# A change to a kernel

A Trainium2 kernel in Tile for eight cores. Each change is traced through the code before it is run; then its result is given, and at the end why.

## The inputs

From the reference program:

~~~python
kernel_name = 'mk_decoder_preln_d2_seqx_r8_e65f01'
~~~

The reference program's inputs, by name, type and shape, before any split over the cores:

~~~text
x: bfloat16 [16, 128, 128]
ctx_1024: bfloat16 [16, 128, 128]
L0_attn_q_heads: bfloat16 [128, 128]
L0_attn_k_heads: bfloat16 [128, 128]
L0_attn_v_heads: bfloat16 [128, 128]
L0_attn_output_proj: bfloat16 [128, 128]
L0_xattn_Wq: bfloat16 [128, 512]
L0_xattn_Wk: bfloat16 [128, 512]
L0_xattn_Wv: bfloat16 [128, 512]
L0_xattn_Wo: bfloat16 [512, 128]
L0_xattn_bo: bfloat16 [128]
L0_ffn_weight: bfloat16 [128, 128]
L1_attn_Wqkv: bfloat16 [384, 128]
L1_attn_Wout: bfloat16 [128, 128]
L1_xattn_Q: bfloat16 [128, 16, 64]
L1_xattn_K: bfloat16 [128, 16, 64]
L1_xattn_V: bfloat16 [128, 16, 64]
L1_xattn_O: bfloat16 [128, 16, 64]
L1_ffn_gate_w: bfloat16 [128, 8]
L1_ffn_gate_b: bfloat16 [8]
L1_ffn_expert_w: bfloat16 [8, 128, 128]
L1_ffn_expert_b: bfloat16 [8, 128]
~~~

## The kernel

This version passes the check below.

~~~python
import math
from concourse import mybir
import concourse.bass as bass
from concourse.libnrt import PhysicalAddress, get_dma_mask_from_physical, logical_to_physical_core_id
CORES = ("core_a", "core_b", "hbm")
BF = mybir.dt.bfloat16
F32 = mybir.dt.float32
I32 = mybir.dt.int32
ALU = mybir.AluOpType
ACTF = mybir.ActivationFunctionType
AX = mybir.AxisListType
ET = mybir.EngineType
P = 128
MAGIC = 12582912.0
BIG = 3.0e38
NENG = 8
NEG = -1.0e30
R_LO, R_HI = math.exp(-80.0), math.exp(60.0)
def input_shard_spec():
    return {
        "x": (CORES, None, None),
        "ctx_1024": (CORES, None, None),
    }
LAT = {"PE": 0.20, "ACT": 0.20, "DVE": 0.14, "POOL": 0.09, "DMA": 0.0}
SAME = {"PE": 0.0, "ACT": 0.14, "DVE": 0.13, "POOL": 0.10, "DMA": 0.0}
class Buf:
    def __init__(self, cls, shape, dt=F32):
        self.cls, self.shape, self.dt = cls, shape, dt
        self.t = None
        self.users = 0
        self.release = 0.0
        self.bank = None
        self.last = {}
    def __getitem__(self, k):
        return self.t[k]
class Op:
    __slots__ = ("alts", "fn", "deps", "succ", "bufs", "prio", "fin", "eng", "idx", "start", "chain")
class Plan:
    def __init__(self, pools, quota):
        self.pools, self.quota = pools, quota
        self.ops, self.W, self.R = [], {}, {}
        self.now = False
        self.chain = 2
        self.bonus = [1.5, 0.0, 1.0]
        self.rot = 0
    @staticmethod
    def _split(k):
        b, p = k if isinstance(k, tuple) else (k, None)
        return (b if isinstance(b, str) else id(b)), p
    def alloc(self, buf, bank):
        buf.bank = bank
        buf.t = self.pools[bank].tile(buf.shape, buf.dt, name=f"bank{bank}")
    def op(self, alts, fn, r=(), w=(), bufs=()):
        if self.now:
            for b in bufs:
                if b.t is None:
                    self.alloc(b, self.rot % len(self.pools))
                    self.rot += 1
            fn(alts[0][0])
            return
        o = Op()
        o.alts, o.fn, o.bufs, o.deps, o.succ, o.fin = alts, fn, bufs, set(), [], None
        o.idx, o.chain = len(self.ops), self.chain
        for k in r:
            b, p = self._split(k)
            for q, x in self.W.get(b, ()):
                if p is None or q is None or p == q:
                    o.deps.add(x)
        for k in w:
            b, p = self._split(k)
            for q, x in self.W.get(b, []) + self.R.get(b, []):
                if p is None or q is None or p == q:
                    o.deps.add(x)
        for k in r:
            b, p = self._split(k)
            self.R.setdefault(b, []).append((p, o))
        for k in w:
            b, p = self._split(k)
            self.W.setdefault(b, []).append((p, o))
        o.deps.discard(o)
        for d in o.deps:
            d.succ.append(o)
        for b in bufs:
            b.users += 1
        self.ops.append(o)
    def run(self, t0):
        ops = self.ops
        for o in reversed(ops):
            dur = min(d for _, d in o.alts)
            e = o.alts[0][0]
            tail = max(((SAME[e] if s.alts[0][0] == e else LAT[e]) + s.prio for s in o.succ), default=0.0)
            o.prio = dur + tail
        for o in ops:
            o.prio += self.bonus[o.chain]
        eng = dict(t0)
        free = [0.0] * len(self.pools)
        active = []
        left = {o: len(o.deps) for o in ops}
        ready = [o for o in ops if not left[o]]
        order = []
        n = len(ops)
        while len(order) < n:
            best = {}
            for o in ready:
                new = [b for b in o.bufs if b.bank is None]
                tb = 0.0
                if new:
                    fr = sorted(f for f in free if f is not None)
                    if len(fr) < len(new):
                        continue
                    tb = fr[len(new) - 1]
                    cls = new[0].cls
                    mine = [b for b in active if b.cls == cls]
                    need = len(mine) + len(new) - self.quota[cls]
                    if need > 0:
                        rel = sorted(b.release for b in mine if b.users == 0)
                        if len(rel) < need:
                            continue
                        tb = max(tb, rel[need - 1])
                for e, d in o.alts:
                    st = 0.0 if e == "DMA" else max(eng[e], tb)
                    for x in o.deps:
                        lat = SAME[e] if x.eng == e else LAT[x.eng]
                        st = max(st, x.fin + lat)
                    for b in o.bufs:
                        for q, f in b.last.items():
                            if q != e:
                                st = max(st, f + LAT[q])
                    best.setdefault(e, []).append((st, o, d, st + d))
            ends = {}
            for e, c in best.items():
                for st, o, d, en in c:
                    if o not in ends or en < ends[o][0]:
                        ends[o] = (en, e)
            pick = None
            for e, c in best.items():
                c = [x for x in c if ends[x[1]][1] == e]
                if not c:
                    continue
                first = min(c, key=lambda x: (x[0], -x[1].prio))
                while True:
                    better = [x for x in c if x[1].prio > first[1].prio and x[0] < first[0] + 0.7 * first[2]
                              and x[0] + 1e-9 >= first[0] and x is not first]
                    if not better:
                        break
                    first = max(better, key=lambda x: x[1].prio)
                    break
                if pick is None or first[0] < pick[0]:
                    pick = (first[0], first[1], e, first[2])
            if pick is None:
                raise RuntimeError("no instruction can be placed")
            st, o, e, d = pick
            o.eng, o.start, o.fin = e, st, st + d
            eng[e] = st + d
            new = [b for b in o.bufs if b.bank is None]
            for b in new:
                k = min((i for i in range(len(free)) if free[i] is not None), key=lambda i: free[i])
                free[k] = None
                for a in [a for a in active if a.bank == k and a.users == 0]:
                    active.remove(a)
                self.alloc(b, k)
                active.append(b)
            o.fn(e)
            for b in o.bufs:
                b.last[e] = o.fin
                if b.cls == "x":
                    continue
                b.users -= 1
                b.release = max(b.release, o.fin + 0.1)
                if b.users == 0:
                    free[b.bank] = b.release
            order.append(o)
            ready.remove(o)
            for s in o.succ:
                left[s] -= 1
                if not left[s]:
                    ready.append(s)
        return max(o.fin for o in ops)
def dve(n, rate=1.04, ptr=0):
    return 0.065 + n * rate * 1e-3 + 0.06 * ptr
def act(n, ptr=0):
    return 0.051 + n * 0.833e-3 + 0.093 * ptr
def pe(*ns):
    return sum(max(0.03, 0.84e-3 * n) for n in ns)
def target(arm):
    phys_of = [logical_to_physical_core_id(i, arm.node_id_4, trn_type="TRN2") for i in range(128)]
    me = phys_of[arm.logical]
    dst = phys_of[arm.logical - arm.logical % 8]
    mask = get_dma_mask_from_physical(me, dst)
    eng = [e for e in range(16) if mask >> e & 1][:NENG]
    return PhysicalAddress.from_phys(dst), sum(1 << e for e in eng)
def kernel(tc, ins, outs):
    nc = tc.nc
    out = outs[0]
    every = [nc.dram_tensor(f"every{s}", [8, P, P], BF) for s in range(2)]
    from contextlib import ExitStack
    with ExitStack() as es:
        cp = es.enter_context(tc.sbuf_pool(name="const", bufs=1))
        fp = es.enter_context(tc.sbuf_pool(name="safe", bufs=2))
        xpool = es.enter_context(tc.tile_pool(name="xps", bufs=1, space=bass.MemoryType.PSUM))
        pools = [es.enter_context(tc.tile_pool(name=f"psb{i}", bufs=1, space=bass.MemoryType.PSUM)) for i in range(6)]
        es.enter_context(tc.manual_schedule())
        cnt, S = [0], None
        def ct(name, shape, dt=BF):
            if S is not None and S.now:
                return fp.tile(shape, dt, name=f"safe_{name}")
            cnt[0] += 1
            return cp.tile(shape, dt, name=f"{name}_{cnt[0]}")
        S = Plan(pools, {0: 4, 1: 4, 2: 2})
        op = S.op
        CPY = {"ACT": nc.scalar.copy, "DVE": nc.vector.tensor_copy}
        nc.scalar.preload_act_table_set("natural_log_exp_and_others")
        def load(name, eng, ap, shape, at):
            t = ct(name, shape)
            eng.dma_start(out=t[:], in_=ap)
            op([("DMA", 0.0)], lambda e: None, w=[t], r=[])
            S.ops[-1].alts = [("DMA", 0.0)]
            S.ops[-1].start = at
            arrive[S.ops[-1]] = at
            return t
        arrive = {}
        x_in = load("x_in", nc.sync, ins["x"][:, :, :].rearrange("b t d -> t b d"), [P, 2, P], 2.5)
        w0 = {}
        w0["q"] = load("w0q", nc.scalar, ins["L0_attn_q_heads"][:, :], [P, P], 2.9)
        w0["k"] = load("w0k", nc.sync, ins["L0_attn_k_heads"][:, :], [P, P], 3.0)
        w0["v"] = load("w0v", nc.scalar, ins["L0_attn_v_heads"][:, :], [P, P], 3.4)
        w0["o"] = load("w0o", nc.sync, ins["L0_attn_output_proj"][:, :], [P, P], 3.6)
        def loadT(name, ap, shape, at):
            t = ct(name, shape)
            nc.sync.dma_start_transpose(out=t[:], in_=ap)
            op([("DMA", 0.0)], lambda e: None, w=[t])
            arrive[S.ops[-1]] = at
            return t
        ctxT = loadT("ctxT", ins["ctx_1024"][:, :, :].rearrange("b t d -> (b t) d"), [P, 2 * P], 4.2)
        xk0 = load("xk0", nc.sync, ins["L0_xattn_Wk"][:, :], [P, 512], 4.6)
        wqT0 = loadT("wqT0", ins["L0_xattn_Wq"][:, :], [P, 4, P], 5.5)
        xv0 = load("xv0", nc.sync, ins["L0_xattn_Wv"][:, :], [P, 512], 6.0)
        wfr = loadT("wfr", ins["L0_ffn_weight"][:, :], [P, P], 6.8)
        xo0 = load("xo0", nc.sync, ins["L0_xattn_Wo"][:, :].rearrange("(c p) o -> p c o", p=P), [P, 4, P], 7.4)
        w1T = loadT("w1T", ins["L1_attn_Wqkv"][:, :], [P, 3 * P], 8.2)
        xk1 = load("xk1", nc.sync, ins["L1_xattn_K"][:, :, :].rearrange("d h a -> d (h a)"), [P, 1024], 9.0)
        w1oT = loadT("w1oT", ins["L1_attn_Wout"][:, :], [P, P], 9.8)
        xv1 = load("xv1", nc.sync, ins["L1_xattn_V"][:, :, :].rearrange("d h a -> d (h a)"), [P, 1024], 10.6)
        wqT1 = loadT("wqT1", ins["L1_xattn_Q"][:, :, :].rearrange("d h a -> d (h a)"), [P, 8, P], 12.0)
        gw = load("gw", nc.sync, ins["L1_ffn_gate_w"][:, :], [P, 8], 12.4)
        woT1 = loadT("woT1", ins["L1_xattn_O"][:, :, :].rearrange("d h a -> d (h a)"), [P, 8, P], 14.0)
        ew = load("ew", nc.sync, ins["L1_ffn_expert_w"][:, :, :].rearrange("e d o -> d e o"), [P, 8, P], 15.0)
        ident = ct("ident", [P, P])
        mask = ct("mask", [P, 4, P])
        ones = ct("ones", [P, P])
        onesf = ct("onesf", [P, P], F32)
        mhalf = ct("mhalf", [P, 1], F32)
        half = ct("half", [P, 1], F32)
        wq_m = [ct(f"wqm{l}", [P, 4, P]) for l in range(2)]
        bo_pad = ct("bo_pad", [P, P])
        gb_pad = ct("gb_pad", [P, 8])
        eb_pad = ct("eb_pad", [P, P])
        st_t = [ct(f"st{s}", [P, 9], F32) for s in range(2)]
        vp = {(l, s): ct(f"vp{l}{s}", [P, 16, 9]) for l in range(2) for s in range(2)}
        vx = {(l, s): ct(f"vx{l}{s}", [P, 8 + 8 * l, 65]) for l in range(2) for s in range(2)}
        wtb = [ct(f"wtb{s}", [P, P]) for s in range(2)]
        rs_all = ct("rs_all", [P, 2, 56], F32)
        def setup(eng, d, w, fn, r=()):
            op([(eng, d)], lambda e: fn(), w=w, r=r)
        def f_ident():
            nc.gpsimd.memset(ident[:], 0.0)
            nc.gpsimd.affine_select(out=ident[:], in_=ident[:], pattern=[[-1, P]],
                                    compare_op=ALU.not_equal, fill=1.0, base=0, channel_multiplier=1)
        def f_mask():
            nc.gpsimd.memset(mask[:], BIG)
            nc.gpsimd.affine_select(out=mask[:], in_=mask[:], pattern=[[0, 4], [1, P]],
                                    compare_op=ALU.is_ge, fill=0.0, base=0, channel_multiplier=-1)
        def f_st():
            nc.vector.memset(mhalf[:], -0.5)
            nc.vector.memset(half[:], 0.5)
            for s in range(2):
                nc.vector.memset(st_t[s][:, 6:8], 0.0)
                nc.vector.memset(st_t[s][:, 8:9], 128.0 * 1e-5)
        setup("POOL", 0.5, [ident], f_ident)
        setup("DVE", 0.3, [mhalf, half, st_t[0], st_t[1]], f_st)
        setup("DVE", 0.27, [(wq_m[0], 9)], lambda: nc.vector.memset(wq_m[0][:], 0.0))
        setup("POOL", 0.45, [(wq_m[1], 9)], lambda: nc.gpsimd.memset(wq_m[1][:], 0.0))
        setup("POOL", 1.05, [mask], f_mask)
        for l in range(2):
            for s in range(2):
                setup("POOL", 0.15, [(vp[l, s], 1)], lambda t=vp[l, s]: nc.gpsimd.memset(t[:], 1.0))
                setup("POOL", 0.1, [(vx[l, s], 99)], lambda t=vx[l, s]: nc.gpsimd.memset(t[:, :, 64:65], 1.0))
        setup("DVE", 0.2, [ones], lambda: nc.vector.memset(ones[:], 1.0))
        setup("POOL", 0.2, [onesf], lambda: nc.gpsimd.memset(onesf[:], 1.0))
        setup("POOL", 0.15, [bo_pad], lambda: nc.gpsimd.memset(bo_pad[:], 0.0))
        setup("POOL", 0.1, [gb_pad], lambda: nc.gpsimd.memset(gb_pad[:], 0.0))
        setup("POOL", 0.15, [eb_pad], lambda: nc.gpsimd.memset(eb_pad[:], 0.0))
        for s in range(2):
            setup("POOL", 0.15, [wtb[s]], lambda s=s: nc.gpsimd.memset(wtb[s][:], 0.0))
        def late_load(t, ap_out, ap_in):
            op([("SP", 0.6)], lambda e: nc.sync.dma_start(out=ap_out, in_=ap_in), w=[t])
            op([("DMA", 2.2)], lambda e: None, w=[t])
        LAT["SP"] = SAME["SP"] = 0.0
        late_load(bo_pad, bo_pad[0:1, :], ins["L0_xattn_bo"][:].unsqueeze(0))
        late_load(gb_pad, gb_pad[0:1, :], ins["L1_ffn_gate_b"][:].unsqueeze(0))
        late_load(eb_pad, eb_pad[0:8, :], ins["L1_ffn_expert_b"][:, :])
        xb = [Buf("x", [P, P]) for s in range(2)]
        for s in range(2):
            xb[s].t = xpool.tile([P, P], F32, name=f"x_ps{s}")
            xb[s].bank = -1
        x_ps = [xb[s].t[:] for s in range(2)]
        def init_x(s):
            nc.tensor.matmul(x_ps[s], ident[:], x_in[:, s, :], start=True, stop=True, skip_group_check=True)
        for s in range(2):
            op([("PE", 0.1)], lambda e, s=s: init_x(s), r=[ident, x_in], w=[f"x{s}"], bufs=[xb[s]])
        def acc(s, pairs, r):
            def f(e):
                for a, b in pairs:
                    nc.tensor.matmul(x_ps[s], a, b, start=False, stop=True, skip_group_check=True)
            op([("PE", pe(*[128] * len(pairs)))], f, r=r, w=[f"x{s}"], bufs=[xb[s]])
        AD = lambda n, rate=1.04: [("ACT", act(n)), ("DVE", dve(n, rate))]
        DA = lambda n, rate=1.04: [("DVE", dve(n, rate)), ("ACT", act(n))]
        def copy(dst, src, n, r, w, bufs, rate=1.04):
            op(AD(n, rate), lambda e: CPY[e](dst(), src()), r=r, w=w, bufs=bufs)
        def stats(s, src, key):
            xbufs = [xb[s]] if isinstance(key, str) else []
            mv = ct("mv", [P, 2], F32)
            op([("DVE", 0.2)], lambda e: nc.vector.bn_stats(out=st_t[s][:, 0:6], in_=src), r=[key, st_t[s]], w=[(st_t[s], 1)], bufs=xbufs)
            op([("DVE", 0.08)], lambda e: nc.vector.bn_aggr(out=mv[:], in_=st_t[s][:]), r=[st_t[s]], w=[mv])
            return mv
        def power(src, expo, key):
            o = ct("pw", [P, 1], F32)
            op([("POOL", 0.505)], lambda e: nc.gpsimd.tensor_tensor(out=o[:], in0=src, in1=expo[:], op=ALU.pow), r=[key, expo], w=[o])
            return o
        def transposed(s, src, name, lo=None):
            tp = Buf(s, [P, P], BF)
            op([("PE", 0.107)], lambda e: nc.tensor.transpose(tp[:], src[:], ident[:]), r=[src, ident], w=[tp], bufs=[tp])
            o = ct(name, [P, P])
            if lo is None:
                copy(lambda: o[:], lambda: tp[:], 128, [tp], [o], [tp], 0.52)
            else:
                op([("DVE", dve(128, 0.52))], lambda e: nc.vector.tensor_scalar_max(o[:], tp[:], lo), r=[tp], w=[o], bufs=[tp])
            return o
        def norm_T(s, src=None):
            src, key = (x_ps[s], f"x{s}") if src is None else src
            mv = stats(s, src, key)
            rstd = power(mv[:, 1:2], mhalf, mv)
            xn = ct("xn", [P, P])
            op([("DVE", 0.32)], lambda e: nc.vector.tensor_scalar(
                out=xn[:], in0=src, scalar1=mv[:, 0:1], scalar2=rstd[:, 0:1], op0=ALU.subtract, op1=ALU.mult),
               r=[key, mv, rstd], w=[xn], bufs=[xb[s]] if isinstance(key, str) else [])
            return transposed(s, xn, "xnT")
        kvoT = {0: ct("kvoT0", [P, 3, P])}
        kT_w, vT_w, oT_w = {}, {}, {}
        def masked(l, src, deps, engs, bufs=()):
            for i in range(4):
                def f(e, i=i):
                    view = lambda t: t.rearrange("p (j i2 e) -> p j i2 e", j=4, i2=4)[:, :, i, :]
                    eng = nc.gpsimd.tensor_copy if e == "POOL" else CPY[e]
                    eng(view(wq_m[l][:, i, :]), view(src()))
                op(engs, f, r=deps + [(wq_m[l], 9)], w=[(wq_m[l], i)], bufs=bufs)
        def prep_attn0():
            tp = [Buf(2, [P, 2, P], BF) for _ in range(2)]
            for c, (i0, i1) in enumerate((("k", "q"), ("v", "o"))):
                def f(e, c=c, i0=i0, i1=i1):
                    nc.tensor.transpose(tp[c][:, 0, :], w0[i0][:], ident[:])
                    nc.tensor.transpose(tp[c][:, 1, :], w0[i1][:], ident[:])
                op([("PE", 0.22)], f, r=[ident, w0[i0], w0[i1]], w=[tp[c]], bufs=[tp[c]])
            masked(0, lambda: tp[0][:, 1, :], [tp[0]], [("DVE", 0.1)], [tp[0]])
            t = kvoT[0]
            op([("DVE", 0.131)], lambda e: nc.vector.tensor_copy(t[:, 0, :], tp[0][:, 0, :]), r=[tp[0]], w=[(t, 0)], bufs=[tp[0]])
            op(AD(256, 0.52), lambda e: CPY[e](t[:, 1:3, :], tp[1][:]), r=[tp[1]], w=[(t, 1)], bufs=[tp[1]])
            kT_w[0], vT_w[0], oT_w[0] = (t[:, 0, :], (t, 0)), (t[:, 1, :], (t, 1)), (t[:, 2, :], (t, 1))
        def prep_attn1():
            masked(1, lambda: w1T[:, 0:P], [w1T], [("POOL", 0.12)])
            kT_w[1], vT_w[1], oT_w[1] = (w1T[:, P:2 * P], w1T), (w1T[:, 2 * P:3 * P], w1T), (w1oT[:], w1oT)
        def project(l, s, xnT):
            ba, bb = Buf(s, [P, 2, P]), Buf(s, [P, 4, P])
            mm = nc.tensor.matmul
            kT, qT = ct("kT", [P, P]), ct("qT", [P, 4, P])
            def f_q(e, b, k, i0):
                for i in range(2):
                    mm(b[:, k + i, :], wq_m[l][:, i0 + i, :], xnT[:], start=True, stop=True)
            op([("PE", 0.107)], lambda e: mm(bb[:, 0, :], kT_w[l][0], xnT[:], start=True, stop=True),
               r=[kT_w[l][1], xnT], w=[(bb, 0)], bufs=[bb])
            op([("PE", 0.21)], lambda e: f_q(e, ba, 0, 0), r=[wq_m[l], xnT], w=[ba], bufs=[ba])
            op([("PE", 0.21)], lambda e: f_q(e, bb, 1, 2), r=[wq_m[l], xnT], w=[(bb, 1)], bufs=[bb])
            op([("PE", 0.107)], lambda e: mm(bb[:, 3, :], xnT[:], vT_w[l][0], start=True, stop=True),
               r=[vT_w[l][1], xnT], w=[(bb, 3)], bufs=[bb])
            op([("DVE", 0.198)], lambda e: nc.vector.tensor_copy(kT[:], bb[:, 0, :]), r=[(bb, 0)], w=[kT], bufs=[bb])
            op([("ACT", 0.264)], lambda e: nc.scalar.copy(qT[:, 0:2, :], ba[:]), r=[ba], w=[(qT, 0)], bufs=[ba])
            op([("DVE", 0.33)], lambda e: nc.vector.tensor_copy(qT[:, 2:4, :], bb[:, 1:3, :]), r=[(bb, 1)], w=[(qT, 1)], bufs=[bb])
            op([("DVE", 0.198)], lambda e: nc.vector.tensor_copy(vp[l, s][:, :, 0:8],
                                                                bb[:, 3, :].rearrange("p (h e) -> p h e", e=8)),
               r=[(bb, 3), (vp[l, s], 1)], w=[(vp[l, s], 2)], bufs=[bb])
            return kT, qT
        def attn(l, s, rs0):
            scale = 1.0 / math.sqrt(8.0)
            xnT = norm_T(s, (x_in[:, s, :], x_in) if l == 0 else None)
            kT, qT = project(l, s, xnT)
            pT = ct("pT", [P, 4, 4, P])
            for jp in range(2):
                sp = [Buf(s, [P, 4, P]) for _ in range(2)]
                def f_s(e, jp=jp, sp=sp):
                    for j in range(2):
                        r = slice(64 * jp + 32 * j, 64 * jp + 32 * j + 32)
                        nc.tensor.matmul(sp[j][:], kT[r, :], qT[r, :, :], start=True, stop=True)
                op([("PE", 0.5)], f_s, r=[kT, qT], w=sp, bufs=sp)
                for jj in range(2):
                    j = 2 * jp + jj
                    b = sp[jj]
                    parts = ((0, 2), (2, 4)) if j == 3 else ((0, 4),)
                    for i0, i1 in parts:
                        k = (pT, (j, i0))
                        n = i1 - i0
                        v = lambda j=j, i0=i0, i1=i1: pT[:, j, i0:i1, :]
                        op([("ACT", act(128 * n))], lambda e, v=v, b=b, i0=i0, i1=i1: nc.scalar.activation(
                            v(), b[:, i0:i1, :], ACTF.Exp, scale=scale), r=[b], w=[k], bufs=[b])
                        if l == 1:
                            op([("DVE", 0.202 * n / 4 + 0.02)], lambda e, v=v: nc.vector.tensor_scalar(
                                out=v(), in0=v(), scalar1=math.exp(10.0), scalar2=math.exp(-10.0),
                                op0=ALU.min, op1=ALU.max), r=[k], w=[k])
                        def f_m(e, v=v, n=n):
                            if e == "POOL":
                                nc.gpsimd.affine_select(out=v(), in_=v(), pattern=[[0, n], [1, P]],
                                                        compare_op=ALU.is_ge, fill=0.0, base=0, channel_multiplier=-1)
                            else:
                                nc.vector.tensor_tensor(out=v(), in0=v(), in1=mask[:, 0:n, :], op=ALU.min)
                        op([("DVE", dve(128 * n, 0.52)), ("POOL", 0.05 + 0.133 * n)], f_m, r=[k, mask], w=[k])
            av = Buf(s, [P, 16, 9])
            for j in range(4):
                for i0, i1 in ((0, 2), (2, 4)) if j == 3 else ((0, 4),):
                    def f_av(e, j=j, i0=i0, i1=i1):
                        for i in range(i0, i1):
                            nc.tensor.matmul(av[:, 4 * j + i, :], pT[:, j, i, :], vp[l, s][:, 4 * j + i, :], start=True, stop=True)
                    op([("PE", 0.03 * (i1 - i0))], f_av, r=[(pT, (j, i0)), vp[l, s]], w=[(av, (j, i0))], bufs=[av])
            attn_out(l, s, rs0, av)
        def attn_out(l, s, rs0, av):
            rs = rs_all[:, s, rs0:rs0 + 16]
            rk = (f"rs{s}", rs0)
            op([("DVE", 0.165)], lambda e: nc.vector.reciprocal(rs, av[:, :, 8]), r=[av], w=[rk], bufs=[av])
            a = ct("a", [P, P])
            op([("DVE", 0.2)], lambda e: nc.vector.tensor_tensor(
                out=a[:].rearrange("p (h e) -> p h e", e=8), in0=av[:, :, 0:8],
                in1=rs.unsqueeze(2).to_broadcast([P, 16, 8]), op=ALU.mult), r=[av, rk], w=[a], bufs=[av])
            aT = transposed(s, a, "aT")
            acc(s, [(aT[:], oT_w[l][0])], [aT, oT_w[l][1]])
        tt, woT = {}, {0: xo0, 1: woT1}
        def prep_x(l, heads, wqT, wk, wv):
            nch = heads // 2
            kT = ct(f"xkT{l}", [P, nch, 2, P])
            t = ct(f"tt{l}", [P, 2, heads, P])
            tt[l] = t
            mm = nc.tensor.matmul
            for c in range(0, nch, 2):
                kp = Buf(2, [P, 2, 2, P])
                def f_k(e, c=c, kp=kp):
                    for i in range(2):
                        mm(kp[:, i, :, :], wk[:, bass.ts(c + i, P)], ctxT[:], start=True, stop=True)
                op([("PE", pe(256, 256))], f_k, r=[wk, ctxT], w=[kp], bufs=[kp])
                copy(lambda c=c: kT[:, c:c + 2, :, :], lambda kp=kp: kp[:], 512, [kp], [(kT, c)], [kp])
                tps = [Buf(2, [P, 2, 2, P]) for _ in range(2)]
                def f_t(e, c=c, tps=tps):
                    for i in range(2):
                        for h in range(2):
                            r = slice(64 * h, 64 * h + 64)
                            mm(tps[h][:, i, :, :], wqT[r, c + i, :], kT[r, c + i, :, :], start=True, stop=True)
                op([("PE", 0.6)], f_t, r=[(kT, c), wqT], w=tps, bufs=tps)
                for h in range(2):
                    copy(lambda h=h, c=c: t[:].rearrange("p s (c f) k -> p f c s k", f=2)[:, h, c:c + 2, :, :],
                         lambda h=h, tps=tps: tps[h][:], 512, [tps[h]], [(t, c // 2)], [tps[h]])
            for c in range(0, heads, 8):
                for s in range(2):
                    vb = Buf(2, [P, 8, 64])
                    op([("PE", pe(512))], lambda e, s=s, c=c, vb=vb: mm(vb[:], ctxT[:, bass.ts(s, P)], wv[:, bass.ds(c * 64, 512)],
                                                                      start=True, stop=True), r=[wv, ctxT], w=[vb], bufs=[vb])
                    copy(lambda s=s, c=c: vx[l, s][:, c:c + 8, 0:64], lambda vb=vb: vb[:], 512,
                         [vb], [(vx[l, s], c // 8)], [vb])
        def xattn(l, s, heads, scale, rs0, bias):
            xnT = norm_T(s)
            if bias is not None:
                acc(s, [(ones[:], bias[:])], [ones, bias])
            groups = [(h, 4) for h in range(0, heads - 4, 4)] + [(heads - 4, 2), (heads - 2, 2)]
            for h0, n in groups:
                g = h0 // 4
                sp, av = Buf(s, [P, n, P]), Buf(s, [P, n, 65])
                pT = ct("xpT", [P, n, P])
                def f_s(e, h0=h0, n=n, sp=sp):
                    for i in range(n):
                        nc.tensor.matmul(sp[:, i, :], tt[l][:, s, h0 + i, :], xnT[:], start=True, stop=True)
                op([("PE", pe(*[128] * n))], f_s, r=[xnT, (tt[l], g)], w=[sp], bufs=[sp])
                op([("ACT", act(128 * n))], lambda e, sp=sp, pT=pT: nc.scalar.activation(pT[:], sp[:], ACTF.Exp, scale=scale),
                   r=[sp], w=[pT], bufs=[sp])
                def f_av(e, h0=h0, n=n, av=av, pT=pT):
                    for i in range(n):
                        nc.tensor.matmul(av[:, i, :], pT[:, i, :], vx[l, s][:, h0 + i, :], start=True, stop=True)
                op([("PE", pe(*[65] * n))], f_av, r=[pT, (vx[l, s], h0 // 8), (vx[l, s], 99)], w=[av], bufs=[av])
                xattn_out(l, s, h0, n, rs0, av)
        def xattn_out(l, s, h0, n, rs0, av):
            tp = Buf(s, [P, n // 2, P], BF)
            a, aT = ct("xa", [P, n, 64]), ct("xaT", [P, n // 2, P])
            rs = rs_all[:, s, rs0 + h0:rs0 + h0 + n]
            rk = (f"rs{s}", rs0 + h0)
            op([("DVE", 0.09)], lambda e, av=av, rs=rs: nc.vector.reciprocal(rs, av[:, :, 64]), r=[av], w=[rk], bufs=[av])
            op([("DVE", dve(64 * n))], lambda e, n=n, av=av, a=a, rs=rs: nc.vector.tensor_tensor(
                out=a[:], in0=av[:, :, 0:64], in1=rs.unsqueeze(2).to_broadcast([P, n, 64]), op=ALU.mult),
               r=[av, rk], w=[a], bufs=[av])
            def f_t(e, n=n, tp=tp, a=a):
                for i in range(n // 2):
                    nc.tensor.transpose(tp[:, i, :], a[:].rearrange("p h e -> p (h e)")[:, bass.ts(i, P)], ident[:])
            op([("PE", pe(*[128] * (n // 2)))], f_t, r=[a, ident], w=[tp], bufs=[tp])
            op(DA(64 * n, 0.52), lambda e, tp=tp, aT=aT: CPY[e](aT[:], tp[:]), r=[tp], w=[aT], bufs=[tp])
            acc(s, [(aT[:, i, :], woT[l][:, h0 // 2 + i, :]) for i in range(n // 2)], [aT, woT[l]])
        def safe_probs(s, sp, scale, clip, causal, pT):
            sc, p, nm = ct("sc", [P, 4, P], F32), ct("sp", [P, 4, P]), ct("snm", [P, 4], F32)
            if clip:
                nc.vector.tensor_scalar(out=sc[:], in0=sp[:], scalar1=scale, scalar2=10.0, op0=ALU.mult, op1=ALU.min)
                nc.vector.tensor_scalar_max(sc[:], sc[:], -10.0)
            else:
                nc.vector.tensor_scalar_mul(sc[:], sp[:], scale)
            if causal:
                nc.gpsimd.affine_select(out=sc[:], in_=sc[:], pattern=[[0, 4], [-1, P]],
                                        compare_op=ALU.is_ge, fill=NEG, base=0, channel_multiplier=1)
            nc.vector.tensor_reduce(nm[:], sc[:], AX.X, ALU.max, negate=True)
            tp = Buf(s, [P, 4, P], BF)
            for i in range(4):
                nc.scalar.activation(p[:, i, :], sc[:, i, :], ACTF.Exp, bias=nm[:, i:i + 1])
            def f(e):
                for i in range(4):
                    nc.tensor.transpose(tp[:, i, :], p[:, i, :], ident[:])
            op([("PE", 0.4)], f, bufs=[tp])
            nc.vector.tensor_copy(pT, tp[:])
        def safe_attn(l, s, rs0):
            xnT = norm_T(s)
            kT, qT = project(l, s, xnT)
            pT = ct("spT", [P, 4, 4, P])
            for j in range(4):
                sp = Buf(s, [P, 4, P])
                r = slice(32 * j, 32 * j + 32)
                def f(e):
                    for i in range(4):
                        nc.tensor.matmul(sp[:, i, :], qT[r, i, :], kT[r, :], start=True, stop=True)
                op([("PE", 0.4)], f, bufs=[sp])
                safe_probs(s, sp, 1.0 / math.sqrt(8.0), l == 1, True, pT[:, j, :, :])
            av = Buf(s, [P, 16, 9])
            def f_av(e):
                for h in range(16):
                    nc.tensor.matmul(av[:, h, :], pT[:, h // 4, h % 4, :], vp[l, s][:, h, :], start=True, stop=True)
            op([("PE", 0.4)], f_av, bufs=[av])
            attn_out(l, s, rs0, av)
        def safe_xattn(l, s, heads, scale, rs0, bias):
            xnT = norm_T(s)
            if bias is not None:
                acc(s, [(ones[:], bias[:])], [])
            for h0 in range(0, heads, 4):
                sp, av, pT = Buf(s, [P, 4, P]), Buf(s, [P, 4, 65]), ct("sxT", [P, 4, P])
                def f(e):
                    for i in range(4):
                        nc.tensor.matmul(sp[:, i, :], xnT[:], tt[l][:, s, h0 + i, :], start=True, stop=True)
                op([("PE", 0.4)], f, bufs=[sp])
                safe_probs(s, sp, scale, False, False, pT[:])
                def f_av(e):
                    for i in range(4):
                        nc.tensor.matmul(av[:, i, :], pT[:, i, :], vx[l, s][:, h0 + i, :], start=True, stop=True)
                op([("PE", 0.4)], f_av, bufs=[av])
                xattn_out(l, s, h0, 4, rs0, av)
        wfT = ct("wfT", [P, P])
        wscale = ct("wscale", [P, 1], F32)
        wscale127 = ct("wscale127", [P, 1], F32)
        def prep_ffn():
            rows, rcp, u, uq = ct("wrows", [P, 1], F32), ct("wrcp", [P, 1], F32), ct("wu", [P, P], F32), ct("wuq", [P, P])
            tot = Buf(2, [P, 1])
            op([("DVE", 0.2)], lambda e: nc.vector.tensor_reduce(rows[:], wfr[:], AX.X, ALU.add, apply_absolute_value=True),
               r=[wfr], w=[rows])
            op([("PE", 0.1)], lambda e: nc.tensor.matmul(tot[:], onesf[:], rows[:], start=True, stop=True),
               r=[rows, onesf], w=[tot], bufs=[tot])
            op([("DVE", 0.07)], lambda e: nc.vector.tensor_scalar(
                out=wscale[:], in0=tot[:], scalar1=1.0 / 16384.0, scalar2=1e-8, op0=ALU.mult, op1=ALU.add),
               r=[tot], w=[wscale], bufs=[tot])
            op([("DVE", 0.07)], lambda e: nc.vector.reciprocal(rcp[:], wscale[:]), r=[wscale], w=[rcp])
            op([("POOL", 0.1)], lambda e: nc.gpsimd.tensor_scalar(
                out=wscale127[:], in0=wscale[:], scalar1=1.0 / 127.0, scalar2=None, op0=ALU.mult), r=[wscale], w=[wscale127])
            op([("DVE", 0.2)], lambda e: nc.vector.tensor_scalar(
                out=u[:], in0=wfr[:], scalar1=rcp[:, 0:1], scalar2=MAGIC, op0=ALU.mult, op1=ALU.add), r=[wfr, rcp], w=[u])
            op([("DVE", 0.135)], lambda e: nc.vector.tensor_scalar(
                out=uq[:], in0=u[:], scalar1=MAGIC, scalar2=1.0, op0=ALU.subtract, op1=ALU.min), r=[u], w=[uq])
            op([("POOL", 0.2)], lambda e: nc.gpsimd.tensor_scalar(
                out=wfT[:], in0=uq[:], scalar1=-1.0, scalar2=None, op0=ALU.max), r=[uq], w=[wfT])
        def ffn(s):
            xk = f"x{s}"
            mv = stats(s, x_ps[s], xk)
            sd = power(mv[:, 1:2], half, mv)
            rstd = power(mv[:, 1:2], mhalf, mv)
            d, am = ct("d", [P, P], F32), ct("am", [P, 1], F32)
            t8, ad, ra, rw, ys = (ct(n, [P, 1], F32) for n in ("t8", "ad", "ra", "rw", "ys"))
            xsb, z, zq = ct("xsb", [P, P], F32), ct("z", [P, P], F32), ct("zq", [P, P])
            op([("DVE", 0.258)], lambda e: nc.vector.tensor_scalar(
                out=d[:], in0=x_ps[s], scalar1=mv[:, 0:1], scalar2=127.0, op0=ALU.subtract, op1=ALU.mult), r=[xk, mv], w=[d], bufs=[xb[s]])
            op([("DVE", 0.2)], lambda e: nc.vector.tensor_reduce(am[:], d[:], AX.X, ALU.max, apply_absolute_value=True),
               r=[d], w=[am])
            op([("ACT", 0.158)], lambda e: nc.scalar.copy(xsb[:], x_ps[s]), r=[xk], w=[xsb], bufs=[xb[s]])
            op([("POOL", 0.15)], lambda e: nc.gpsimd.tensor_scalar(
                out=t8[:], in0=sd[:], scalar1=1e-8, scalar2=None, op0=ALU.mult), r=[sd], w=[t8])
            op([("DVE", 0.07)], lambda e: nc.vector.scalar_tensor_tensor(
                out=ad[:], in0=am[:], scalar=1.0 / 127.0, in1=t8[:], op0=ALU.mult, op1=ALU.add), r=[am, t8], w=[ad])
            op([("DVE", 0.07)], lambda e: nc.vector.reciprocal(ra[:], ad[:]), r=[ad], w=[ra])
            op([("DVE", 0.2)], lambda e: nc.vector.tensor_scalar(
                out=z[:], in0=d[:], scalar1=ra[:, 0:1], scalar2=MAGIC, op0=ALU.mult, op1=ALU.add), r=[d, ra], w=[z])
            op([("DVE", 0.135)], lambda e: nc.vector.tensor_scalar(
                out=zq[:], in0=z[:], scalar1=MAGIC, scalar2=127.0, op0=ALU.subtract, op1=ALU.min), r=[z], w=[zq])
            op([("POOL", 0.15)], lambda e: nc.gpsimd.tensor_tensor(out=rw[:], in0=rstd[:], in1=wscale127[:], op=ALU.mult),
               r=[rstd, wscale127], w=[rw])
            op([("POOL", 0.15)], lambda e: nc.gpsimd.tensor_tensor(out=ys[:], in0=ad[:], in1=rw[:], op=ALU.mult),
               r=[ad, rw], w=[ys])
            zT = transposed(s, zq, "zT", lo=-128.0)
            y = Buf(s, [P, P])
            op([("PE", 0.1)], lambda e: nc.tensor.matmul(y[:], zT[:], wfT[:], start=True, stop=True), r=[zT, wfT], w=[y], bufs=[y])
            op([("DVE", 0.263)], lambda e: nc.vector.scalar_tensor_tensor(
                out=x_ps[s], in0=y[:], scalar=ys[:, 0:1], in1=xsb[:], op0=ALU.mult, op1=ALU.add),
               r=[y, ys, xsb], w=[xk], bufs=[y, xb[s]])
        xfin = [ct(f"xfin{s}", [P, P]) for s in range(2)]
        def moe(s):
            xnT = norm_T(s)
            mm = nc.tensor.matmul
            g = Buf(s, [P, 8])
            yp = [Buf(s, [P, 4, P]) for _ in range(2)]
            macc = Buf(s, [P, P])
            T1 = lambda n, w=1: ct(n, [P, w], F32)
            nm, ex, se, thr, wts, wsum, wg, rw = (T1("nm"), T1("ex", 8), T1("se"), T1("thr"), T1("wts", 8), T1("wsum"),
                                                  T1("wg"), T1("rw"))
            yw = ct("yw", [P, 8, P])
            xsb = ct("xsm", [P, P], F32)
            op([("ACT", 0.158)], lambda e: nc.scalar.copy(xsb[:], x_ps[s]), r=[f"x{s}"], w=[xsb], bufs=[xb[s]])
            def f_g(e):
                mm(g[:], ones[:], gb_pad[:], start=True, stop=False)
                mm(g[:], xnT[:], gw[:], start=False, stop=True)
            op([("PE", 0.1)], f_g, r=[ones, gb_pad, xnT, gw], w=[g], bufs=[g])
            for c in range(2):
                op([("PE", pe(512))], lambda e, c=c: mm(yp[c][:], xnT[:], ew[:, 4 * c:4 * c + 4, :], start=True, stop=True),
                   r=[xnT, ew], w=[yp[c]], bufs=[yp[c]])
            op([("DVE", 0.073)], lambda e: nc.vector.tensor_reduce(nm[:], g[:], AX.X, ALU.max, negate=True),
               r=[g], w=[nm], bufs=[g])
            op([("ACT", 0.25)], lambda e: nc.scalar.activation(ex[:], g[:], ACTF.Exp, bias=nm[:, 0:1], accum_out=se[:]),
               r=[g, nm], w=[ex, se], bufs=[g])
            op([("DVE", 0.07)], lambda e: nc.vector.tensor_scalar_mul(thr[:], se[:], 0.1), r=[se], w=[thr])
            op([("DVE", 0.138)], lambda e: nc.vector.scalar_tensor_tensor(
                out=wts[:], in0=ex[:], scalar=thr[:, 0:1], in1=ex[:], op0=ALU.is_ge, op1=ALU.mult, accum_out=wsum[:]),
               r=[ex, thr], w=[wts, wsum])
            dg = ct("dg", [P, 8, P])
            op([("ACT", 0.478)], lambda e: nc.scalar.copy(yw[:, 0:4, :], yp[0][:]), r=[yp[0]], w=[(yw, 0)], bufs=[yp[0]])
            op([("DVE", 0.598), ("ACT", 0.478)], lambda e: CPY[e](yw[:, 4:8, :], yp[1][:]), r=[yp[1]], w=[(yw, 1)], bufs=[yp[1]])
            def f_d(e, i):
                if e == "ACT":
                    nc.scalar.activation(dg[:, i, :], ident[:], ACTF.Copy, scale=wts[:, i:i + 1])
                else:
                    eng = nc.gpsimd if e == "POOL" else nc.vector
                    eng.tensor_scalar(out=dg[:, i, :], in0=ident[:], scalar1=wts[:, i:i + 1], scalar2=None, op0=ALU.mult)
            for i in range(8):
                op([("DVE", 0.163), ("ACT", 0.29)], lambda e, i=i: f_d(e, i), r=[ident, wts], w=[(dg, i)])
            op([("POOL", 0.1)], lambda e: nc.gpsimd.tensor_copy(wtb[s][:, 0:8], wts[:]), r=[wts], w=[wtb[s]])
            wtT = transposed(s, wtb[s], "wtT")
            op([("PE", 0.1)], lambda e: mm(macc[:], wtT[:], eb_pad[:], start=True, stop=True, skip_group_check=True),
               r=[wtT, eb_pad], w=[macc], bufs=[macc])
            for i in range(8):
                op([("PE", 0.107)], lambda e, i=i: mm(macc[:], dg[:, i, :], yw[:, i, :], start=False, stop=True, skip_group_check=True),
                   r=[(yw, i // 4), (dg, i)], w=[(macc, i)], bufs=[macc])
            op([("DVE", 0.07)], lambda e: nc.vector.tensor_scalar_max(wg[:], wsum[:], 1e-30), r=[wsum], w=[wg])
            op([("DVE", 0.07)], lambda e: nc.vector.reciprocal(rw[:], wg[:]), r=[wg], w=[rw])
            op([("DVE", 0.263)], lambda e: nc.vector.scalar_tensor_tensor(
                out=xfin[s][:], in0=macc[:], scalar=rw[:, 0:1], in1=xsb[:], op0=ALU.mult, op1=ALU.add),
               r=[macc, rw, xsb], w=[xfin[s]], bufs=[macc])
        flag = ct("flag", [P, 1], I32)
        def guard():
            rk = ["rs0", "rs1"]
            mn, mx, b1 = (ct(n, [P, 1], F32) for n in ("gmn", "gmx", "gb1"))
            bad, cntb = ct("gbad", [P, 1]), Buf(2, [P, 1])
            r = rs_all[:].rearrange("p s n -> p (s n)")
            op([("DVE", 0.18)], lambda e: nc.vector.tensor_reduce(mn[:], r, AX.X, ALU.min), r=rk, w=[mn])
            op([("DVE", 0.18)], lambda e: nc.vector.tensor_reduce(mx[:], r, AX.X, ALU.max), r=rk, w=[mx])
            op([("DVE", 0.07)], lambda e: nc.vector.tensor_scalar(out=b1[:], in0=mn[:], scalar1=R_LO, scalar2=None, op0=ALU.is_lt),
               r=[mn], w=[b1])
            op([("DVE", 0.07)], lambda e: nc.vector.scalar_tensor_tensor(
                out=bad[:], in0=mx[:], scalar=R_HI, in1=b1[:], op0=ALU.is_gt, op1=ALU.add), r=[mx, b1], w=[bad])
            op([("PE", 0.05)], lambda e: nc.tensor.matmul(cntb[:], ones[:], bad[:], start=True, stop=True),
               r=[bad, ones], w=[cntb], bufs=[cntb])
            op([("DVE", 0.07)], lambda e: nc.vector.tensor_copy(flag[:], cntb[:]), r=[cntb], w=[flag], bufs=[cntb])
        prep_attn0()
        prep_x(0, 8, wqT0, xk0, xv0)
        prep_ffn()
        prep_attn1()
        prep_x(1, 16, wqT1, xk1, xv1)
        for s in range(2):
            S.chain = s
            attn(0, s, 0)
            xattn(0, s, 8, 0.125, 16, bo_pad)
            ffn(s)
            attn(1, s, 24)
            xattn(1, s, 16, 1.0, 40, None)
            moe(s)
        S.chain = 2
        guard()
        for o, at in arrive.items():
            o.alts = [("DMA", at)]
        end = S.run({"PE": 0.0, "ACT": 1.6, "DVE": 0.2, "POOL": 0.4, "DMA": 0.0, "SP": 9.0})
        print("planned", end)
        S.now = True
        unsafe = nc.values_load(flag[0:1, 0:1], min_val=0, max_val=256)
        with tc.If(unsafe > 0):
            for s in range(2):
                init_x(s)
                safe_attn(0, s, 0)
                safe_xattn(0, s, 8, 0.125, 16, bo_pad)
                ffn(s)
                safe_attn(1, s, 24)
                safe_xattn(1, s, 16, 1.0, 40, None)
                moe(s)
        with tc.collective(replica_groups=[list(range(8))], shared_outs=[every[0][:, :, :], every[1][:, :, :]], sems=2) as cc:
            for s in range(2):
                for arm in tc.SwitchCoreId([ET.Pool], n=256):
                    pa, em = target(arm)
                    r = arm.logical % 8
                    cc.remote_dma(every[s][r, :, :], xfin[s][:], remote_sem=cc.sems[s], pid=pa.pnc,
                                  routing_id=pa.rid, dma_engine_mask=em)
                    if r == 0:
                        cc.wait_inc(cc.sems[s], NENG * 8, acquire=[every[s][:, :, :]])
        o = out[:, :, :].rearrange("(r b) t d -> r b t d", b=2)
        for k in range(2):
            for arm in tc.SwitchCoreId([ET.SP], n=256):
                if arm.logical % 8 == 0:
                    nc.sync.dma_start(out=o[:, k, :, :], in_=every[k][:, :, :])
~~~

## The check

Each version is built for the chip and then run in the instruction-level simulator with its race detector on. The run must end, and the outputs must be finite and agree with the reference within bounds. A version can fail by a data race, a semaphore race, a deadlock, NaN or inf, wrong values, a read of memory that it has not written, or a refusal by the build. The simulator fills memory that was never written with NaN and refuses most reads of bytes that still belong to an earlier tile. Tile gives a tile its slot at its first write; tiles of one tag take their slots in the order in which the code first writes them, while other ready work may be reordered; a deadlock over slots is found when the kernel is built.

## Change 1, to the kernel above

~~~diff
--- before.py
+++ after.py
@@ -614,17 +614,23 @@
                 out=x_ps[s], in0=y[:], scalar=ys[:, 0:1], in1=xsb[:], op0=ALU.mult, op1=ALU.add),
                r=[y, ys, xsb], w=[xk], bufs=[y, xb[s]])
         xfin = [ct(f"xfin{s}", [P, P]) for s in range(2)]
+        maccs = [Buf(s, [P, P]) for s in range(2)]
+        for s in range(2):
+            maccs[s].users = 1
+        gate = [(ct("wsum", [P, 1], F32), ct("rw", [P, 1], F32), ct("xsm", [P, P], F32)) for s in range(2)]
+        def moe_end(s):
+            nc.vector.scalar_tensor_tensor(out=xfin[s][:], in0=maccs[s][:], scalar=gate[s][1][:, 0:1], in1=gate[s][2][:],
+                                           op0=ALU.mult, op1=ALU.add)
         def moe(s):
             xnT = norm_T(s)
             mm = nc.tensor.matmul
             g = Buf(s, [P, 8])
             yp = [Buf(s, [P, 4, P]) for _ in range(2)]
-            macc = Buf(s, [P, P])
+            macc = maccs[s]
             T1 = lambda n, w=1: ct(n, [P, w], F32)
-            nm, ex, se, thr, wts, wsum, wg, rw = (T1("nm"), T1("ex", 8), T1("se"), T1("thr"), T1("wts", 8), T1("wsum"),
-                                                  T1("wg"), T1("rw"))
+            nm, ex, se, thr, wts, wg = T1("nm"), T1("ex", 8), T1("se"), T1("thr"), T1("wts", 8), T1("wg")
+            wsum, rw, xsb = gate[s]
             yw = ct("yw", [P, 8, P])
-            xsb = ct("xsm", [P, P], F32)
             op([("ACT", 0.158)], lambda e: nc.scalar.copy(xsb[:], x_ps[s]), r=[f"x{s}"], w=[xsb], bufs=[xb[s]])
             def f_g(e):
                 mm(g[:], ones[:], gb_pad[:], start=True, stop=False)
@@ -654,17 +660,15 @@
                 op([("DVE", 0.163), ("ACT", 0.29)], lambda e, i=i: f_d(e, i), r=[ident, wts], w=[(dg, i)])
             op([("POOL", 0.1)], lambda e: nc.gpsimd.tensor_copy(wtb[s][:, 0:8], wts[:]), r=[wts], w=[wtb[s]])
             wtT = transposed(s, wtb[s], "wtT")
-            op([("PE", 0.1)], lambda e: mm(macc[:], wtT[:], eb_pad[:], start=True, stop=True, skip_group_check=True),
-               r=[wtT, eb_pad], w=[macc], bufs=[macc])
             for i in range(8):
-                op([("PE", 0.107)], lambda e, i=i: mm(macc[:], dg[:, i, :], yw[:, i, :], start=False, stop=True, skip_group_check=True),
-                   r=[(yw, i // 4), (dg, i)], w=[(macc, i)], bufs=[macc])
+                op([("PE", 0.107)], lambda e, i=i: mm(macc[:], dg[:, i, :], yw[:, i, :], start=(i == 0), stop=True, skip_group_check=True),
+                   r=[(yw, i // 4), (dg, i)] + ([(macc, 0)] if i else []), w=[(macc, i)], bufs=[macc])
+            op([("PE", 0.1)], lambda e: mm(macc[:], wtT[:], eb_pad[:], start=False, stop=True, skip_group_check=True),
+               r=[wtT, eb_pad, (macc, 0)], w=[(macc, 8)], bufs=[macc])
             op([("DVE", 0.07)], lambda e: nc.vector.tensor_scalar_max(wg[:], wsum[:], 1e-30), r=[wsum], w=[wg])
             op([("DVE", 0.07)], lambda e: nc.vector.reciprocal(rw[:], wg[:]), r=[wg], w=[rw])
-            op([("DVE", 0.263)], lambda e: nc.vector.scalar_tensor_tensor(
-                out=xfin[s][:], in0=macc[:], scalar=rw[:, 0:1], in1=xsb[:], op0=ALU.mult, op1=ALU.add),
-               r=[macc, rw, xsb], w=[xfin[s]], bufs=[macc])
         flag = ct("flag", [P, 1], I32)
+        regs = []
         def guard():
             rk = ["rs0", "rs1"]
             mn, mx, b1 = (ct(n, [P, 1], F32) for n in ("gmn", "gmx", "gb1"))
@@ -679,6 +683,10 @@
             op([("PE", 0.05)], lambda e: nc.tensor.matmul(cntb[:], ones[:], bad[:], start=True, stop=True),
                r=[bad, ones], w=[cntb], bufs=[cntb])
             op([("DVE", 0.07)], lambda e: nc.vector.tensor_copy(flag[:], cntb[:]), r=[cntb], w=[flag], bufs=[cntb])
+            def f(e):
+                regs.append(nc.values_load(flag[0:1, 0:1], engines=(ET.PE, ET.Activation, ET.DVE, ET.Pool),
+                                           min_val=0, max_val=256))
+            op([("DVE", 0.5)], f, r=[flag], w=["regs"])
         prep_attn0()
         prep_x(0, 8, wqT0, xk0, xv0)
         prep_ffn()
@@ -692,15 +700,15 @@
             attn(1, s, 24)
             xattn(1, s, 16, 1.0, 40, None)
             moe(s)
-        S.chain = 2
+        S.chain = 0
         guard()
         for o, at in arrive.items():
             o.alts = [("DMA", at)]
         end = S.run({"PE": 0.0, "ACT": 1.6, "DVE": 0.2, "POOL": 0.4, "DMA": 0.0, "SP": 9.0})
         print("planned", end)
         S.now = True
-        unsafe = nc.values_load(flag[0:1, 0:1], min_val=0, max_val=256)
-        with tc.If(unsafe > 0):
+        S.pools = [p for i, p in enumerate(pools) if i not in (maccs[0].bank, maccs[1].bank)]
+        with tc.If(regs[0] > 0):
             for s in range(2):
                 init_x(s)
                 safe_attn(0, s, 0)
@@ -709,6 +717,8 @@
                 safe_attn(1, s, 24)
                 safe_xattn(1, s, 16, 1.0, 40, None)
                 moe(s)
+        for s in range(2):
+            moe_end(s)
         with tc.collective(replica_groups=[list(range(8))], shared_outs=[every[0][:, :, :], every[1][:, :, :]], sems=2) as cc:
             for s in range(2):
                 for arm in tc.SwitchCoreId([ET.Pool], n=256):
~~~

### Trace

1. The hunks, in order.
- `maccs`: two class-s PSUM Bufs [128,128] F32, made outside `moe`, with `users = 1`. `gate` holds three const tiles per sequence. `moe_end(s)` is a new DVE instruction that reads macc, rw and xsm and writes `xfin[s]`.
- Head of `moe`: `macc`, `wsum`, `rw` and `xsb` now come from outside.
- Tail of `moe`: the expert matmuls come first, with `start=(i == 0)`; the bias matmul is last, key 8; the write of xfin leaves.
- `guard`: a planned op calls `values_load` for four engines and appends to `regs`.
- `S.chain = 0` for the guard.
- `S.pools` is replaced by a filtered list of the PSUM pools, and the If tests `regs[0]`.
- `moe_end` is called for both sequences after the If.

2. Accumulation in macc. Trip i=0 has `start=True`, overwrites, and leaves the bits of its 128 columns set. Trips 1..7 carry `[(macc, 0)]` in r and w=(macc,i), so the planner emits each after trip 0. The bias op also reads (macc,0). Could a later `start` wipe the sum? Only i=0 has it, and macc holds its bank alone. The Trainium skill's PSUM page says matmul writes land in issue order, so the later ones add. The sum is the old one in another order. In immediate mode the loop emits 0..7 and then the bias. Correct.

3. Lifetime of macc. `users` starts at 1, nine ops raise it to 10, and nine decrements in `run` leave 1. `if b.users == 0: free[b.bank] = b.release` never fires, so `free[bank]` stays None and no later Buf of the plan takes that bank. That is what a read by `moe_end` after the plan needs.

4. Can the planner run out of banks? There are six pools, with one lost after chain 0's macc and two after both. The largest simultaneous request is two new Bufs: `sp`, under quota 4, and `tps` in `prep_x`, under quota 2. With macc0 held, chain 1 has five banks for attention. In `moe`, yp[0] and yp[1] each release through a copy and g through the Exp activation, none of which takes a new bank, and the transpose needs one. The guard's `cntb` needs one of class 2. No hold-and-wait cycle appears, so "no instruction can be placed" is not reached by this count.

5. Gate tiles: who writes them before `moe_end`? `xsb` by the ACT copy, `wsum` by accum_out, `rw` by the reciprocal, all in the planned `moe`, and again under the same tiles if the If is taken. `moe_end` is emitted after both and Tile orders it. It has one PSUM input (`maccs[s]`), with xsm in SBUF, which is legal for VectorE.

6. The register. `flag` is written by DVE and the load op has r=[flag], so it is emitted after that. Its list names PE, Activation, DVE and Pool. The If body calls `init_x`, the safe functions, `ffn` and `moe`, whose instructions are on PE, ACT, DVE and Pool; no `nc.sync` occurs there. Whether the builder wants a value for SP as well is not shown. The guard's dependency on "rs0" and "rs1" covers every reciprocal, so an earlier priority does not lose a term.

7. The If body with the filtered list. `moe(s)` finds `maccs[s].t` set, so `if b.t is None` skips it and the same tile is rewritten. Other Bufs take `self.rot % len(self.pools)`, now modulo 4. In `moe` the allocations run norm tp (k), g (k+1), yp[0] (k+2), yp[1] (k+3), wtT tp (k+4 = k), and by then the norm tp has been read for the last time. No tile is needed after a successor in its pool.

8. What does `alloc` do with the new index? `buf.t = self.pools[bank].tile(buf.shape, buf.dt, name=f"bank{bank}")`. During the plan, index i meets pool `psb{i}`, so every tile of that pool is named `bank{i}` and shares its one slot. After the filter, index and pool no longer agree. With macc banks a<b, for example a=1, b=3, the list is psb0, psb2, psb4, psb5: index 1 asks psb2 for a tile named "bank1", index 2 asks psb4 for "bank2", index 3 asks psb5 for "bank3".

9. Does a name choose the slot? The kernel itself shows it. `xpool` has bufs=1, and its two tiles `x_ps0` and `x_ps1`, from one call line, are live together through the whole plan; with one shared slot the second could never be written. `cp` has bufs=1 and numbers every name for the same reason. Conversely the psb pools make dozens of tiles under one name, which share one slot. So the name serves as the tag, and tiles of another tag in the same pool need another slot of their own.

10. Is there room? PSUM has 8 banks, and each PSUM tile of this kernel is padded to one bank. `xpool` uses 2 (two names) and psb0..psb5 use 6: 8 of 8. In the example, psb2, psb4 and psb5 each gain a second name, so 11 banks are asked for. Every mismatched index adds one.

11. Could the mapping be the identity? Only if the maccs lie in banks 4 and 5, leaving psb0..psb3. The bank comes from `min(..., key=lambda i: free[i])`, the bank free for longest at that moment; nothing steers it to 4 or 5. The plan's exact banks cannot be computed by hand here, but there are 15 possible pairs and one is harmless.

12. Is the If body actually traced? Yes, it is a runtime condition, so both paths are built. `rot` increments through dozens of Bufs and hits all four indices; the first mismatched `tile` is in `safe_attn` for s=0 or soon after.

13. Weighing. Arithmetic, lifetimes and the dependency keys close. The fault is the renumbered bank index inside the tile's name: it adds slots to pools when PSUM is already full. It is met at build time, before any run, on nearly every placement of the two maccs. The forecast is a refusal for lack of PSUM space; the remaining doubt is the placement in banks 4 and 5, or a looser use of names by the builder.

Verdict before the run: the build refuses it (chance of passing: 17 in 100).

### Result

The version was refused by the build.

~~~text
ValueError: Not enough space for pool "psb3" with 4 kb per partition, max_allocated=0 in MemoryType.PSUM. There was 1 banks left
Pool allocated at kernel.py:235
~~~

## Trying a fix

Steps 8 to 10 found this. The 4 kb of psb3 are two one-bank names; one bank left means psb0 to psb2 took five, which fits macc in psb0 and in psb4 or psb5. Only the rotation must skip banks: choosing among original indices keeps `bank{bank}` with its pool.

~~~diff
--- before.py
+++ after.py
@@ -39,4 +39,5 @@
     def __init__(self, pools, quota):
         self.pools, self.quota = pools, quota
+        self.banks = list(range(len(pools)))
         self.ops, self.W, self.R = [], {}, {}
         self.now = False
@@ -55,5 +56,5 @@
             for b in bufs:
                 if b.t is None:
-                    self.alloc(b, self.rot % len(self.pools))
+                    self.alloc(b, self.banks[self.rot % len(self.banks)])
                     self.rot += 1
             fn(alts[0][0])
@@ -708,5 +709,5 @@
         print("planned", end)
         S.now = True
-        S.pools = [p for i, p in enumerate(pools) if i not in (maccs[0].bank, maccs[1].bank)]
+        S.banks = [i for i in range(len(pools)) if i not in (maccs[0].bank, maccs[1].bank)]
         with tc.If(regs[0] > 0):
             for s in range(2):
~~~

Each psb pool now sees one name, so PSUM asks for 2 + 6 = 8 banks. The If body rotates over four pools and never touches either macc bank; `moe` needs four before its fifth Buf reuses the first. The remaining risk is what the pool error may have hidden: `values_load` leaves SP out while the If tests `regs[0]`, and macc is read after the join. Both look sound from the code, so a pass is likely. Chance of passing: 77 in 100.

The patched version passed the check.

The pass confirms the cause and the cure: each psb pool keeps one name, with no order added and nothing of the change given up. It was not run on a chip. Deriving the name in `alloc` from the pool would be another place. The forecast's "never touches either macc bank" is false: in the If body `moe` rewrites `maccs[s]`; other Bufs stay out.

## Why change 1 failed

Tiles of different names and no `tag` or `offset` in one pool take separate slots, and a PSUM slot here is a whole bank; the kernel's code and the message show the first. The eight banks come from the PSUM page of the Trainium skill. Before the change index i always met pool `psb{i}`, in the plan and in immediate mode alike, so `name=f"bank{bank}"` gave each pool one name.

On a chip. The build refuses this version, so no program exists and nothing reaches a chip.

The trace in hindsight. The forecast was right. Steps 8 to 10 decided it: index and pool part after the filter, the name picks the slot, and PSUM already stands at 8 of 8. They hold.

The example of step 10 (banks 1 and 3) recounts to 11, but it is not the placement that the message suggests. With 0 and 4 or 5 all four indices mismatch, which asks for 12.

The result settles both doubts of step 13: the accumulators were not in banks 4 and 5, and the builder does separate slots by name. Step 6 left open whether SP needs the register; the patched version keeps the same four engines and passes, so the build does not demand it. The trace named no second fault, and the run showed none.

To carry over. When a change filters or reorders a list of PSUM pools, check whether an index into that list also forms a tile's name. If so, recount the names per pool against the eight banks.
